# A change to a kernel

A Trainium2 kernel in Tile. Each change is traced through the code before it is run; then its result is given, and at the end why.

## The inputs

From the reference program:

~~~python
kernel_name = 'mk_hybrid_d2_jaxref_r8_948e2f'
~~~

The reference program's inputs, by name, type and shape:

~~~text
L0_attn_a_x: float32 [2, 1024, 128]
L0_attn_a_query_proj: float32 [16, 64, 128]
L0_attn_a_key_proj: float32 [128, 64]
L0_attn_a_value_proj: float32 [128, 64]
L0_attn_a_output_proj: float32 [128, 16, 64]
L0_attn_b_w_q: float32 [16, 64, 128]
L0_attn_b_w_k: float32 [16, 64, 128]
L0_attn_b_w_v: float32 [16, 64, 128]
L0_attn_b_w_o: float32 [128, 1024]
L0_ffn_weight: float32 [128, 128]
L0_ffn_bias: float32 [128]
L1_attn_a_Wq: float32 [128, 16, 64]
L1_attn_a_Wkv_down: float32 [128, 32]
L1_attn_a_Wk_up: float32 [32, 16, 64]
L1_attn_a_Wv_up: float32 [32, 16, 64]
L1_attn_a_Wout: float32 [16, 64, 128]
L1_attn_b_Q_w: float32 [16, 128, 64]
L1_attn_b_Q_b: float32 [16, 64]
L1_attn_b_K_w: float32 [16, 128, 64]
L1_attn_b_K_b: float32 [16, 64]
L1_attn_b_V_w: float32 [16, 128, 64]
L1_attn_b_V_b: float32 [16, 64]
L1_attn_b_O_w: float32 [16, 64, 128]
L1_attn_b_O_b: float32 [128]
L1_ffn_router: float32 [128, 8]
L1_ffn_experts_gate: float32 [8, 128, 64]
L1_ffn_experts_up: float32 [8, 128, 64]
L1_ffn_experts_down: float32 [8, 64, 128]
L1_ffn_shared_gate: float32 [128, 128]
L1_ffn_shared_up: float32 [128, 128]
L1_ffn_shared_down: float32 [128, 128]
~~~

## The kernel

This version passes the check below.

~~~python
from collections import deque
from contextlib import ExitStack
import concourse.bass as bass
import concourse.tile as tile
from concourse import mybir
from concourse.masks import make_identity
from concourse._compat import with_exitstack
F32 = mybir.dt.float32
BF16 = mybir.dt.bfloat16
I32 = mybir.dt.int32
AF = mybir.ActivationFunctionType
ALU = mybir.AluOpType
AX = mybir.AxisListType
PSUM = bass.MemoryType.PSUM
P = 128
B, S, D = 2, 1024, 128
NT = S // P
H, DH = 16, 64
NPAIR = H // 2
QB = 512
NQB = S // QB
TPB = QB // P
AB = 256
NAB = S // AB
TPA = AB // P
NE, DE = 8, 64
LD = 32
MXB = 32
NEG = -float(2.0**100)
SCALE = 1.0 / 8.0
@with_exitstack
def kernel_body(ctx: ExitStack, tc: tile.TileContext, a: dict, out: bass.AP):
    nc = tc.nc
    const = ctx.enter_context(tc.tile_pool(name="const", bufs=1))
    wpool = ctx.enter_context(tc.tile_pool(name="attn_w", bufs=1))
    xpool = ctx.enter_context(tc.tile_pool(name="x", bufs=1))
    lnp = ctx.enter_context(tc.tile_pool(name="ln", bufs=1))
    work = ctx.enter_context(tc.tile_pool(name="work", bufs=2))
    small = ctx.enter_context(tc.tile_pool(name="small", bufs=4))
    qkp = ctx.enter_context(tc.tile_pool(name="qk", bufs=2))
    attp = ctx.enter_context(tc.tile_pool(name="att", bufs=3))
    probp = ctx.enter_context(tc.tile_pool(name="prob", bufs=2))
    probTp = ctx.enter_context(tc.tile_pool(name="probT", bufs=1))
    ps_s = ctx.enter_context(tc.tile_pool(name="ps_s", bufs=2, space=PSUM))
    ps_av = ctx.enter_context(tc.tile_pool(name="ps_av", bufs=1, space=PSUM))
    ps_m = ctx.enter_context(tc.tile_pool(name="ps_m", bufs=3, space=PSUM))
    x_sb = []
    for b in range(B):
        xb = xpool.tile([P, NT, D], F32, tag=f"x{b}", name=f"x{b}")
        for g in range(NT // TPB):
            nc.sync.dma_start(
                out=xb[:, g * TPB : (g + 1) * TPB, :],
                in_=a["x"][b, g * QB : (g + 1) * QB, :].rearrange("(t p) d -> p t d", p=P),
            )
        x_sb.append(xb)
    def load_attn(names):
        w = {}
        for key, src in names.items():
            ap = a[src]
            if key == "wo":
                t = wpool.tile([P, NPAIR, D], F32, tag="wo", name=f"wo_{src}")
                nc.sync.dma_start(out=t, in_=ap.rearrange("(c p) d -> p c d", p=P))
            elif key == "wk2":
                t = wpool.tile([D, 2, DH], F32, tag=key, name=f"{key}_{src}")
                for h in range(2):
                    nc.sync.dma_start(out=t[:, h, :], in_=ap)
            else:
                t = wpool.tile(list(ap.shape), F32, tag=key, name=f"{key}_{src}")
                nc.sync.dma_start(out=t, in_=ap)
            w[key] = t
        return w
    w_names = [
        {"wk2": "l0a_wk", "wv1": "l0a_wv", "wq": "l0a_wq"},
        {"wq": "l0b_wq", "wk": "l0b_wk", "wv": "l0b_wv"},
        None,
        {"wq": "l1b_wq", "wk": "l1b_wk", "wv": "l1b_wv"},
    ]
    wo_names = ["l0a_wo", "l0b_wo", "l1a_wo", "l1b_wo"]
    weights = {0: load_attn(w_names[0])}
    wo = {0: load_attn({"wo": wo_names[0]})["wo"]}
    ident = const.tile([P, P], F32, tag="ident", name="ident")
    make_identity(nc, ident)
    stats = {}
    def norms(b, nm):
        mv = small.tile([P, NT, 2], F32, tag="bmv", name=f"bmv_{nm}", bufs=2)
        va = small.tile([P, NT], F32, tag="lnva", name=f"lnva_{nm}", bufs=2)
        y = small.tile([P, NT], F32, tag="lny", name=f"lny_{nm}", bufs=2)
        t2 = small.tile([P, NT], F32, tag="lnt", name=f"lnt_{nm}", bufs=2)
        stats[nm] = mv, y
        for g in range(NQB):
            st = small.tile([P, TPB, nc.vector.BN_STATS_DIM], F32, tag="bst", name=f"bst_{nm}_{g}")
            for t in range(TPB):
                nc.vector.bn_stats(out=st[:, t, :], in_=x_sb[b][:, g * TPB + t, :])
                nc.vector.bn_aggr(out=mv[:, g * TPB + t, :], in_=st[:, t, :])
                if t % 2:
                    yield
        nc.vector.tensor_scalar(out=va, in0=mv[:, :, 1], scalar1=1e-5, scalar2=None, op0=ALU.add)
        nc.vector.tensor_scalar(
            out=t2.bitcast(I32), in0=va.bitcast(I32), scalar1=1, scalar2=None,
            op0=ALU.arith_shift_right,
        )
        nc.vector.tensor_scalar(
            out=y.bitcast(I32), in0=t2.bitcast(I32), scalar1=-1.0, scalar2=float(0x5F3759DF),
            op0=ALU.mult, op1=ALU.add,
        )
        for _ in range(3):
            nc.gpsimd.tensor_tensor(out=t2, in0=y, in1=y, op=ALU.mult)
            nc.gpsimd.tensor_tensor(out=t2, in0=t2, in1=va, op=ALU.mult)
            nc.gpsimd.tensor_scalar(
                out=t2, in0=t2, scalar1=-0.5, scalar2=1.5, op0=ALU.mult, op1=ALU.add
            )
            nc.gpsimd.tensor_tensor(out=y, in0=y, in1=t2, op=ALU.mult)
            yield
    def normed(b, g, nm):
        mv, y = stats[nm]
        xn = lnp.tile([P, TPB, D], F32, tag="xn", name=f"xn_{nm}_{g}")
        for t in range(TPB):
            n = g * TPB + t
            nc.vector.tensor_scalar(
                out=xn[:, t, :], in0=x_sb[b][:, n, :], scalar1=mv[:, n, 0:1],
                scalar2=y[:, n : n + 1], op0=ALU.subtract, op1=ALU.mult,
            )
        return xn
    def add_bias(b, g, bias):
        xt = group(b, g)
        nc.gpsimd.tensor_tensor(
            out=xt, in0=xt, in1=bias.unsqueeze(1).to_broadcast([P, TPB, D]), op=ALU.add
        )
    def transpose_into(xT, xn, nm):
        pt = ps_m.tile([P, QB], F32, tag="pm", name=f"pt_{nm}")
        for t in range(TPB):
            nc.tensor.transpose(pt[:, t * P : (t + 1) * P], xn[:, t, :], ident)
        nc.scalar.copy(xT, pt)
    def group(b, g):
        return x_sb[b][:, g * TPB : (g + 1) * TPB, :]
    def mx_round(src, n, nm):
        nb = n // MXB
        blk = src.rearrange("p (c k) -> p c k", k=MXB)
        sc = small.tile([P, QB // MXB], F32, tag="mxs", name=f"mxs_{nm}")
        rs = small.tile([P, QB // MXB], F32, tag="mxr", name=f"mxr_{nm}")
        nc.vector.tensor_reduce(
            out=sc[:, :nb], in_=blk, axis=AX.X, op=ALU.max, apply_absolute_value=True
        )
        nc.vector.tensor_scalar(
            out=sc[:, :nb], in0=sc[:, :nb], scalar1=1.0 / 7.5, scalar2=1e-30,
            op0=ALU.mult, op1=ALU.max,
        )
        nc.vector.reciprocal(out=rs[:, :nb], in_=sc[:, :nb])
        yield None
        def tmp(k):
            return work.tile([P, QB], F32, tag="f512", name=f"mx{k}_{nm}", bufs=6)[:, :n]
        y, m, t, r = tmp("y"), tmp("m"), tmp("t"), tmp("r")
        nc.vector.tensor_tensor(
            out=y.rearrange("p (c k) -> p c k", k=MXB), in0=blk,
            in1=rs[:, :nb].unsqueeze(2).to_broadcast([P, nb, MXB]), op=ALU.mult,
        )
        nc.vector.tensor_scalar(
            out=m.bitcast(I32), in0=y.bitcast(I32), scalar1=0x7F800000, scalar2=None,
            op0=ALU.bitwise_and,
        )
        yield None
        nc.vector.tensor_scalar(out=m, in0=m, scalar1=1.0, scalar2=None, op0=ALU.max)
        big = 1.5 * 2.0**20
        nc.vector.scalar_tensor_tensor(out=t, in0=m, scalar=big, in1=y, op0=ALU.mult, op1=ALU.add)
        yield None
        nc.vector.scalar_tensor_tensor(out=r, in0=m, scalar=-big, in1=t, op0=ALU.mult, op1=ALU.add)
        nc.vector.tensor_tensor(out=t, in0=r, in1=y, op=ALU.subtract)
        yield None
        nc.vector.scalar_tensor_tensor(out=t, in0=t, scalar=16.0, in1=m, op0=ALU.mult, op1=ALU.is_ge)
        nc.vector.scalar_tensor_tensor(out=t, in0=t, scalar=0.125, in1=m, op0=ALU.mult, op1=ALU.mult)
        yield None
        nc.vector.tensor_tensor(out=r, in0=r, in1=t, op=ALU.subtract)
        nc.vector.tensor_tensor(
            out=y.rearrange("p (c k) -> p c k", k=MXB), in0=r.rearrange("p (c k) -> p c k", k=MXB),
            in1=sc[:, :nb].unsqueeze(2).to_broadcast([P, nb, MXB]), op=ALU.mult,
        )
        yield y
    ffn_wT = const.tile([P, D], F32, tag="ffn_wT", name="ffn_wT")
    def quantize_weight():
        for wd in mx_round(ffn_w, D, "w"):
            yield
        pw = ps_m.tile([P, QB], F32, tag="pm", name="pw")
        nc.tensor.transpose(pw[:, :D], wd, ident)
        nc.scalar.copy(ffn_wT, pw[:, :D])
        yield
    def dense_group(nm, b, g, last):
        k = f"{nm}{b}{g}"
        xt = group(b, g)
        xn = normed(b, g, f"{nm}{b}")
        add_bias(b, g, ffn_bias)
        yield
        for xd in mx_round(xn.rearrange("p t d -> p (t d)"), QB, k):
            yield
        xT = lnp.tile([P, QB], F32, tag="xTf", name=f"xT_{k}")
        transpose_into(xT, xd.rearrange("p (t d) -> p t d", d=D), k)
        yield
        po = ps_m.tile([P, TPB, D], F32, tag="pm", name=f"po_{k}")
        for t in range(TPB):
            nc.tensor.matmul(
                po[:, t, :], lhsT=xT[:, t * P : (t + 1) * P], rhs=ffn_wT, start=True, stop=True
            )
        nc.vector.tensor_tensor(out=xt, in0=xt, in1=po, op=ALU.add)
        yield
    def moe_group(nm, b, g, last):
        k = f"{nm}{b}{g}"
        xt = group(b, g)
        xT = lnp.tile([P, QB], F32, tag="xTf", name=f"xT_{k}")
        xn = normed(b, g, f"{nm}{b}")
        yield
        transpose_into(xT, xn, k)
        yield
        pr = ps_m.tile([P, TPB, NE], F32, tag="pm", name=f"pr_{k}")
        for t in range(TPB):
            nc.tensor.matmul(
                pr[:, t, :], lhsT=xT[:, t * P : (t + 1) * P], rhs=m_router, start=True, stop=True
            )
        mx = small.tile([P, TPB], F32, tag="rmx", name=f"rmx_{k}")
        nc.vector.tensor_reduce(out=mx, in_=pr, axis=AX.X, op=ALU.max)
        pb = small.tile([P, TPB, NE], F32, tag="rpb", name=f"rpb_{k}")
        nc.vector.tensor_tensor(
            out=pb, in0=pr, in1=mx.unsqueeze(2).to_broadcast([P, TPB, NE]), op=ALU.subtract
        )
        nc.scalar.activation(pb, pb, AF.Exp)
        yield
        sm = small.tile([P, TPB], F32, tag="rsm", name=f"rsm_{k}")
        nc.vector.tensor_reduce(out=sm, in_=pb, axis=AX.X, op=ALU.add)
        nc.vector.reciprocal(out=sm, in_=sm)
        nc.vector.tensor_tensor(
            out=pb, in0=pb, in1=sm.unsqueeze(2).to_broadcast([P, TPB, NE]), op=ALU.mult
        )
        yield
        pe = pb.unsqueeze(3).to_broadcast([P, TPB, NE, NE])
        pj = pb.unsqueeze(2).to_broadcast([P, TPB, NE, NE])
        gt = work.tile([P, TPB, NE, NE], F32, tag="rgt", name=f"rgt_{k}", bufs=1)
        eq = work.tile([P, TPB, NE, NE], F32, tag="req", name=f"req_{k}", bufs=1)
        nc.vector.tensor_tensor(out=gt, in0=pj, in1=pe, op=ALU.is_gt)
        nc.vector.tensor_tensor(out=eq, in0=pj, in1=pe, op=ALU.is_equal)
        nc.vector.tensor_tensor(
            out=eq, in0=eq, in1=lower.unsqueeze(1).to_broadcast([P, TPB, NE, NE]), op=ALU.mult
        )
        yield
        nc.vector.tensor_tensor(out=gt, in0=gt, in1=eq, op=ALU.add)
        rank = small.tile([P, TPB, NE], F32, tag="rrk", name=f"rrk_{k}")
        nc.vector.tensor_reduce(out=rank, in_=gt, axis=AX.X, op=ALU.add)
        coef = small.tile([P, TPB, NE], F32, tag="rcf", name=f"rcf_{k}")
        nc.vector.scalar_tensor_tensor(
            out=coef, in0=rank, scalar=1.5, in1=pb, op0=ALU.is_lt, op1=ALU.mult
        )
        yield
        pc = ps_m.tile([NE, QB], F32, tag="pm", name=f"pc_{k}")
        for t in range(TPB):
            nc.tensor.transpose(pc[:, t * P : (t + 1) * P], coef[:, t, :], ident)
        coefT = work.tile([NE, QB], F32, tag="cfT", name=f"cfT_{k}", bufs=1)
        nc.scalar.copy(coefT, pc)
        yield
        hid = []
        for c in range(NE // 2 + 1):
            wg = m_gate[:, c * P : (c + 1) * P] if c < NE // 2 else m_sgate
            wu = m_up[:, c * P : (c + 1) * P] if c < NE // 2 else m_sup
            gg = ps_m.tile([P, QB], F32, tag="pm", name=f"gg_{k}_{c}")
            nc.tensor.matmul(gg, lhsT=wg, rhs=xT, start=True, stop=True)
            sg = work.tile([P, QB], F32, tag="t512", name=f"sg_{k}_{c}")
            nc.scalar.activation(sg, gg, AF.Tanh, scale=0.5)
            nc.vector.scalar_tensor_tensor(
                out=sg, in0=sg, scalar=1.0, in1=gg, op0=ALU.add, op1=ALU.mult
            )
            yield
            uu = ps_m.tile([P, QB], F32, tag="pm", name=f"uu_{k}_{c}")
            nc.tensor.matmul(uu, lhsT=wu, rhs=xT, start=True, stop=True)
            hc = work.tile([P, QB], F32, tag="f512", name=f"hid_{k}_{c}", bufs=6)
            nc.vector.scalar_tensor_tensor(
                out=hc, in0=sg, scalar=0.5, in1=uu, op0=ALU.mult, op1=ALU.mult
            )
            hid.append(hc)
            if c < NE // 2:
                cb = ps_m.tile([P, QB], F32, tag="pm", name=f"cb_{k}_{c}")
                nc.tensor.matmul(
                    cb, lhsT=sel[:, c].rearrange("e h d -> e (h d)"), rhs=coefT,
                    start=True, stop=True,
                )
                nc.vector.tensor_tensor(out=hc, in0=hc, in1=cb, op=ALU.mult)
            yield
        po = ps_m.tile([P, TPB, D], F32, tag="pm", name=f"po_{k}")
        for t in range(TPB):
            for c in range(NE // 2 + 1):
                nc.tensor.matmul(
                    po[:, t, :], lhsT=hid[c][:, t * P : (t + 1) * P],
                    rhs=m_down[:, c, :] if c < NE // 2 else m_sdown,
                    start=(c == 0), stop=(c == NE // 2),
                )
            if t % 2:
                yield
        nc.vector.tensor_tensor(out=xt, in0=xt, in1=po, op=ALU.add)
        if last:
            nc.sync.dma_start(
                out=out[b, g * QB : (g + 1) * QB, :].rearrange("(t p) d -> p t d", p=P), in_=xt
            )
        yield
    layers = [
        dict(nm="a", causal=False, kind="shared", ffn=dense_group, fnm="f"),
        dict(nm="b", causal=True, kind="full", ffn=dense_group, fnm="g"),
        dict(nm="c", causal=True, kind="latent", ffn=moe_group, fnm="m"),
        dict(nm="d", causal=True, kind="bias", ffn=moe_group, fnm="n"),
    ]
    xTs, kvs, qT, kT, vs = {}, {}, {}, {}, {}
    ROWS = [slice(h * DH, (h + 1) * DH) for h in range(2)]
    QUARTERS = [slice(r * LD, (r + 1) * LD) for r in range(4)]
    def absorb():
        wq = const.tile([D, NPAIR, 2, 2, LD], F32, tag="c_wqk", name="c_wqk")
        for h in range(2):
            ph = ps_m.tile([P, NPAIR, 2, LD], F32, tag="pm", name=f"pwqk_{h}")
            for p in range(NPAIR):
                nc.tensor.matmul(
                    ph[:, p].rearrange("d r c -> d (r c)"), lhsT=c_wqT[ROWS[h], p, :],
                    rhs=c_wkT[ROWS[h], p].rearrange("k r c -> k (r c)"), start=True, stop=True,
                )
            nc.scalar.copy(wq[:, :, h], ph)
            yield
        weights[2] = {"wq": wq.rearrange("d p h r c -> d (p h r c)")}
        wo[2] = const.tile([P, NPAIR, D], F32, tag="c_wvo", name="c_wvo")
        n = NPAIR // 2
        for hf in range(2):
            for h in range(2):
                ph = ps_m.tile([P, n, D], F32, tag="pm", name=f"pwvo_{hf}{h}")
                for p in range(n):
                    nc.tensor.matmul(
                        ph[ROWS[h], p, :],
                        lhsT=c_wvT[ROWS[h], hf * n + p].rearrange("k r c -> k (r c)"),
                        rhs=c_wo[ROWS[h], hf * n + p, :], start=True, stop=True,
                    )
                nc.scalar.copy(wo[2][ROWS[h], hf * n : (hf + 1) * n], ph[ROWS[h]])
                yield
    def start_batch(li, b):
        L, w = layers[li], weights.get(li)
        k = f"{L['nm']}{b}"
        xT = lnp.tile([P, S], F32, tag="xT", name=f"xT_{k}", bufs=2)
        yield from norms(b, k)
        for g in range(NQB):
            xn = normed(b, g, k)
            if L["kind"] == "bias":
                add_bias(b, g, b_o)
            yield
            transpose_into(xT[:, g * QB : (g + 1) * QB], xn, f"{k}_{g}")
            yield
        xTs[li, b] = kvs[li, b] = xT
        if L["kind"] == "latent":
            lT = work.tile([P, S], F32, tag="latT", name=f"latT_{k}", bufs=2)
            for hf in range(NQB):
                pl = ps_m.tile([P, QB], F32, tag="pm", name=f"pl_{k}_{hf}")
                cols = slice(hf * QB, (hf + 1) * QB)
                nc.tensor.matmul(
                    pl, lhsT=wkvd.rearrange("d r c -> d (r c)"), rhs=xT[:, cols],
                    start=True, stop=True,
                )
                nc.scalar.copy(lT[:, cols], pl)
                yield
            lat = work.tile([P, NT, LD], F32, tag="lat", name=f"lat_{k}", bufs=2)
            pl = ps_m.tile([P, NT, LD], F32, tag="pm", name=f"pl_{k}")
            for t in range(NT):
                nc.tensor.matmul(
                    pl[:, t, :], lhsT=xT[:, t * P : (t + 1) * P], rhs=wkvd[:, 0, :],
                    start=True, stop=True,
                )
            nc.scalar.copy(lat, pl)
            yield
            for p in range(NPAIR):
                kT[li, b, p], vs[li, b, p] = lT, lat
        if L["kind"] == "shared":
            kk = qkp.tile([P, S], F32, tag="k", name=f"k_{k}")
            for hf in range(NQB):
                pk = ps_m.tile([P, QB], F32, tag="pm", name=f"pk_{k}_{hf}")
                cols = slice(hf * QB, (hf + 1) * QB)
                nc.tensor.matmul(
                    pk, lhsT=w["wk2"].rearrange("p h d -> p (h d)"), rhs=xT[:, cols],
                    start=True, stop=True,
                )
                nc.scalar.copy(kk[:, cols], pk)
                yield
            v = qkp.tile([P, NT, 2, DH], F32, tag="v", name=f"v_{k}")
            pv = ps_m.tile([P, NT, DH], F32, tag="pm", name=f"pv_{k}")
            for t in range(NT):
                nc.tensor.matmul(
                    pv[:, t, :], lhsT=xT[:, t * P : (t + 1) * P], rhs=w["wv1"],
                    start=True, stop=True,
                )
            nc.scalar.copy(v[:, :, 0, :], pv)
            nc.vector.tensor_copy(v[:, :, 1, :], pv)
            yield
            for p in range(NPAIR):
                kT[li, b, p], vs[li, b, p] = (kk, kk), v
    def exchange(o, i):
        for h in range(2):
            nc.sync.dma_start(out=o[ROWS[h], :], in_=i[ROWS[1 - h], :])
    def project(u):
        li, b, p = u
        L, w = layers[li], weights[li]
        k = f"{L['nm']}{b * NPAIR + p}"
        hd = slice(p * P, (p + 1) * P)
        latent = L["kind"] == "latent"
        q = qkp.tile([P, S], F32, tag="q", name=f"q_{k}")
        qx = None if latent else qkp.tile([P, S], F32, tag="qx", name=f"qx_{k}")
        qT[u] = q, qx
        for hf in range(NQB):
            cols = slice(hf * QB, (hf + 1) * QB)
            pp = ps_m.tile([P, QB], F32, tag="pm", name=f"pq_{k}_{hf}")
            nc.tensor.matmul(
                pp, lhsT=w["wq"][:, hd], rhs=xTs[li, b][:, cols], start=True, stop=True
            )
            if L["kind"] == "bias":
                nc.scalar.activation(
                    q[:, cols], pp, AF.Identity, bias=b_q[:, p : p + 1], scale=SCALE
                )
            else:
                nc.scalar.mul(q[:, cols], pp, SCALE)
            if hf == NQB - 1 and not latent:
                exchange(qx, q)
            yield
        if L["kind"] in ("shared", "latent"):
            return
        kk = qkp.tile([P, S], F32, tag="k", name=f"k_{k}")
        kx = qkp.tile([P, S], F32, tag="kx", name=f"kx_{k}")
        kT[u] = kk, kx
        for hf in range(NQB):
            cols = slice(hf * QB, (hf + 1) * QB)
            pp = ps_m.tile([P, QB], F32, tag="pm", name=f"pk_{k}_{hf}")
            nc.tensor.matmul(
                pp, lhsT=w["wk"][:, hd], rhs=kvs[li, b][:, cols], start=True, stop=True
            )
            if L["kind"] == "bias":
                nc.scalar.activation(kk[:, cols], pp, AF.Identity, bias=b_k[:, p : p + 1])
            else:
                nc.scalar.copy(kk[:, cols], pp)
            if hf == NQB - 1:
                exchange(kx, kk)
            yield
        v = vs[u] = qkp.tile([P, NT, 2, DH], F32, tag="v", name=f"v_{k}")
        for hf in range(NQB):
            pv = ps_m.tile([P, TPB, P], F32, tag="pm", name=f"pv_{k}_{hf}")
            for t in range(TPB):
                kt = hf * TPB + t
                nc.tensor.matmul(
                    pv[:, t, :], lhsT=kvs[li, b][:, kt * P : (kt + 1) * P], rhs=w["wv"][:, hd],
                    start=True, stop=True,
                )
            o = v[:, hf * TPB : (hf + 1) * TPB].rearrange("p t h d -> p t (h d)")
            if hf == 0:
                nc.scalar.copy(o, pv)
            else:
                nc.vector.tensor_copy(o, pv)
            yield
    def tag_of(u):
        li, b, p = u
        return f"{layers[li]['nm']}{b * NPAIR + p}"
    FULL_STEPS = [[qt] for qt in range(NT)]
    CAUSAL_STEPS = [[7], [6, 0], [5, 1], [4, 2], [3]]
    BANKS = {False: [[0, 1], [2, 3]], True: [[3], [0, 2], [1]]}
    probT, pv_of = {}, {}
    def keys(u, qt):
        return qt + 1 if layers[u[0]]["causal"] else NT
    def step_of(u, qts):
        k = f"{tag_of(u)}_{qts[0]}"
        at = {}
        if len(qts) == 2:
            at = {qts[1]: 0, qts[0]: keys(u, qts[1]) * P}
        else:
            at = {qts[0]: QB - min(QB, keys(u, qts[0]) * P // 2)}
        return dict(
            u=u, qts=qts, at=at, k=k, pr=probp.tile([P, 2, S], F32, tag="pr", name=f"pr_{k}")
        )
    def scores(st):
        u, qts, at, k = st["u"], st["qts"], st["at"], st["k"]
        causal, latent = layers[u[0]]["causal"], layers[u[0]]["kind"] == "latent"
        sc = [ps_s.tile([P, 2 * QB], F32, tag="sc", name=f"sc_{k}_{h}") for h in range(2)]
        rows = LD if latent else DH
        un, ov = (unit4, over4) if latent else (unit, over)
        def operands(h, half):
            if latent:
                return QUARTERS[2 * h + half], qT[u][0], kT[u]
            x = 1 if h != half else 0
            return ROWS[half], qT[u][x], kT[u][x]
        def product(h, half, qt, k0, k1, diagonal):
            r, q, kk = operands(h, half)
            yield nc.tensor.matmul(
                sc[h][:, at[qt] + k0 : at[qt] + k1], lhsT=q[r, qt * P : (qt + 1) * P],
                rhs=kk[r, k0:k1], start=True, stop=not diagonal,
            )
            d = at[qt] + qt * P
            for f in range(P // rows if diagonal else 0):
                yield nc.tensor.matmul(
                    sc[h][:, d + f * rows : d + P], lhsT=un[r, f, :], rhs=ov[r, f, f * rows :],
                    start=False, stop=(f == P // rows - 1),
                )
        def lower(h):
            if len(qts) == 2:
                yield from product(h, 0, qts[1], 0, keys(u, qts[1]) * P, True)
            yield from product(h, 0, qts[0], 0, QB - at[qts[0]], False)
        def upper(h):
            mid = QB - at[qts[0]]
            yield from product(h, 1, qts[0], mid, keys(u, qts[0]) * P, causal)
        def in_turn(gens):
            while gens:
                gens = [g for g in gens if next(g, None) is not None]
        if latent:
            in_turn([half(h) for h in range(2) for half in (lower, upper)])
        nmaxs = []
        for h in range(2):
            if not latent:
                in_turn([lower(h), upper(h)])
            nmax = small.tile([P, len(qts)], F32, tag="nmax", name=f"nmax_{k}_{h}")
            for n, qt in enumerate(qts):
                c = slice(at[qt], at[qt] + keys(u, qt) * P)
                nc.vector.tensor_reduce(
                    out=nmax[:, n : n + 1], in_=sc[h][:, c], axis=AX.X, op=ALU.max, negate=True
                )
            nmaxs.append(nmax)
        return sc, nmaxs
    def exponentials(st, h, sc, nmax):
        u, k = st["u"], f"{st['k']}_{h}"
        tot = small.tile([P, len(st["qts"])], F32, tag="tot", name=f"tot_{k}")
        for n, qt in enumerate(st["qts"]):
            c = slice(st["at"][qt], st["at"][qt] + keys(u, qt) * P)
            nc.scalar.activation(
                st["pr"][:, h, c], sc[:, c], AF.Exp, bias=nmax[:, n : n + 1],
                accum_out=tot[:, n : n + 1],
            )
        return st, h, tot
    def normalize(st, h, tot):
        u, pr, k = st["u"], st["pr"], f"{st['k']}_{h}"
        rec = small.tile([P, len(st["qts"])], F32, tag="rec", name=f"rec_{k}")
        nc.vector.reciprocal(out=rec, in_=tot)
        for n, qt in enumerate(st["qts"]):
            c = slice(st["at"][qt], st["at"][qt] + keys(u, qt) * P)
            nc.gpsimd.tensor_scalar(
                out=pr[:, h, c], in0=pr[:, h, c], scalar1=rec[:, n : n + 1], scalar2=1.0,
                op0=ALU.mult, op1=ALU.mult,
            )
    def transposes(st):
        u, pr = st["u"], st["pr"]
        causal = layers[u[0]]["causal"]
        parts = [
            (qt, k0, min(k0 + 2, keys(u, qt)))
            for qt in st["qts"] for k0 in range(0, keys(u, qt), 2)
        ]
        for n, (qt, k0, k1) in enumerate(parts):
            qb, cols = qt // TPA, slice(qt % TPA * P, (qt % TPA + 1) * P)
            if (u, qb) not in probT:
                nk = (qb + 1) * TPA if causal else NT
                full = nk > NT // 2 + 1
                probT[u, qb] = probTp.tile(
                    [P, 2, NT if full else nk, AB], F32, tag="prT" if full else f"prT{nk}",
                    name=f"prT_{tag_of(u)}_{qb}", bufs=2 if full else 1,
                )
            pt = ps_m.tile([P, 2, 2, P], F32, tag="pm", name=f"pp_{tag_of(u)}_{qt}_{k0}")
            for h in range(2):
                for kt in range(k0, k1):
                    c0 = st["at"][qt] + kt * P
                    nc.tensor.transpose(pt[:, h, kt - k0, :], pr[:, h, c0 : c0 + P], ident)
            o, i = probT[u, qb][:, :, k0:k1, cols], pt[:, :, : k1 - k0, :]
            if n % 2:
                nc.scalar.copy(o, i)
            else:
                nc.vector.tensor_copy(o, i)
            yield
    def weigh(u, qb, bank, kt, ends):
        li, b, p = u
        causal = layers[li]["causal"]
        nkt = keys(u, (qb + 1) * TPA - 1)
        n, nb = bank.index(qb), len(bank)
        if kt == 0 and n == 0:
            pv_of[u] = ps_av.tile([P, 2, AB], F32, tag="av", name=f"av_{tag_of(u)}_{qb}")
        av = pv_of[u]
        c0 = max(0, kt - qb * TPA) * P if causal else 0
        pT = probT[u, qb]
        for h in range(2):
            if layers[li]["kind"] == "latent":
                o = av[QUARTERS[2 * h + kt % 2], n]
                if kt == 1 and c0:
                    nc.tensor.matmul(
                        o[:, :c0], lhsT=zeros, rhs=pT[:, h, 0, :c0], start=True, stop=True
                    )
                nc.tensor.matmul(
                    o[:, c0:], lhsT=vs[u][:, kt, :], rhs=pT[:, h, kt, c0:], start=(kt < 2),
                    stop=(kt >= nkt - 2),
                )
            else:
                nc.tensor.matmul(
                    av[ROWS[h], n, c0:], lhsT=vs[u][:, kt, h, :], rhs=pT[:, h, kt, c0:],
                    start=(kt == 0), stop=(kt == nkt - 1),
                )
        if ends:
            o = attp.tile([P, 2, AB], F32, tag="at", name=f"attnT_{tag_of(u)}_{qb}")
            if layers[li]["kind"] == "bias":
                nc.scalar.activation(
                    o[:, :nb], av[:, :nb], AF.Identity, bias=b_v[:, p : p + 1]
                )
            else:
                nc.scalar.copy(o[:, :nb], av[:, :nb])
            outs.append((u, bank, o))
    def out_product(u, bank, attnT):
        li, b, p = u
        nb = len(bank)
        po = ps_m.tile([P, 2, TPA, D], F32, tag="pm", name=f"po_{tag_of(u)}_{bank[0]}")
        for n in range(nb):
            for t in range(TPA):
                nc.tensor.matmul(
                    po[:, n, t, :], lhsT=attnT[:, n, t * P : (t + 1) * P], rhs=wo[li][:, p, :],
                    start=True, stop=True,
                )
        xt = x_sb[b].rearrange("p (n t) d -> p n t d", t=TPA)
        xt = xt[:, bank[0] : bank[-1] + 1 : max(1, bank[-1] - bank[0])]
        nc.vector.tensor_tensor(out=xt, in0=xt, in1=po[:, :nb], op=ALU.add)
        done[li, b] = done.get((li, b), 0) + 1
        if done[li, b] == NPAIR * len(BANKS[layers[li]["causal"]]):
            side.append(between(li, b))
    def between(li, b):
        L = layers[li]
        if b == B - 1 and li in (0, 2):
            wo[li + 1] = load_attn({"wo": wo_names[li + 1]})["wo"]
        yield from norms(b, f"{L['fnm']}{b}")
        for g in range(NQB):
            yield from L["ffn"](L["fnm"], b, g, li == 3)
        if li < 3:
            yield from start_batch(li + 1, b)
    units = [(li, b, p) for li in range(4) for b in range(B) for p in range(NPAIR)]
    steps = []
    for n, u in enumerate(units):
        qtss = CAUSAL_STEPS if layers[u[0]]["causal"] else FULL_STEPS
        steps += [(n, u, qts, i, len(qtss)) for i, qts in enumerate(qtss)]
    def drain(gen):
        for _ in gen:
            pass
    def some(queue, n):
        while n >= 1 and queue:
            try:
                next(queue[0])
                n -= 1
            except StopIteration:
                queue.popleft()
        return n
    side, products, outs, waiting, complete, done = deque(), deque(), deque(), deque(), {}, {}
    def products_of(u, qb):
        causal = layers[u[0]]["causal"]
        bank = next(x for x in BANKS[causal] if qb in x)
        nkt = keys(u, (qb + 1) * TPA - 1)
        return [(u, qb, bank, kt, qb == bank[-1] and kt == nkt - 1) for kt in range(nkt)]
    def weigh_some(n):
        while n and products:
            part = products.popleft()
            weigh(*part)
            n -= 1
            if part[-1]:
                return
    ctx.enter_context(tc.manual_schedule())
    drain(start_batch(0, 0))
    drain(project(units[0]))
    def mask_of(n, nm):
        res = []
        for what, op, fill in (("unit", ALU.not_equal, 1.0), ("over", ALU.is_ge, NEG)):
            t = work.tile([P, P // n, P], F32, tag="f512", name=f"{what}{nm}_f", bufs=6)
            nc.gpsimd.memset(t, 0.0)
            for r in range(0, P, n):
                for f in range(P // n):
                    nc.gpsimd.affine_select(
                        out=t[r : r + n, f, :], in_=t[r : r + n, f, :], pattern=[[-1, P]],
                        compare_op=op, fill=fill, base=f * n, channel_multiplier=1,
                    )
            o = const.tile([P, P // n, P], BF16, tag=f"{what}{nm}", name=f"{what}{nm}")
            nc.vector.tensor_copy(o, t)
            res.append(o)
        return res
    unit, over = mask_of(DH, "")
    unit4, over4 = mask_of(LD, "4")
    zeros = const.tile([P, LD], F32, tag="zeros", name="zeros")
    nc.gpsimd.memset(zeros, 0.0)
    sel = const.tile([NE, NE // 2, 2, DE], F32, tag="sel", name="sel")
    nc.gpsimd.memset(sel, 1.0)
    nc.gpsimd.affine_select(
        out=sel, in_=sel, pattern=[[-2, NE // 2], [-1, 2], [0, DE]], compare_op=ALU.is_equal,
        fill=0.0, base=0, channel_multiplier=1,
    )
    lower = const.tile([P, NE, NE], F32, tag="lower", name="lower")
    nc.gpsimd.memset(lower, 1.0)
    nc.gpsimd.affine_select(
        out=lower, in_=lower, pattern=[[1, NE], [-1, NE]], compare_op=ALU.is_gt,
        fill=0.0, base=0, channel_multiplier=0,
    )
    def load_const(name, shape, src, eng=nc.sync):
        t = const.tile(shape, F32, tag=name, name=name)
        eng.dma_start(out=t, in_=src)
        return t
    ffn_w = load_const("ffn_w", [P, D], a["ffn_w"])
    ffn_bias = load_const("ffn_bias", [P, D], a["ffn_b"].partition_broadcast(P))
    wkvd = const.tile([D, 4, LD], F32, tag="wkvd", name="wkvd")
    for r in range(4):
        nc.sync.dma_start(out=wkvd[:, r, :], in_=a["l1a_wkvd"])
    c_wqT = wpool.tile([P, NPAIR, D], F32, tag="wk", name="c_wqT")
    c_wo = wpool.tile([P, NPAIR, D], F32, tag="wv", name="c_wo")
    for t, src in ((c_wqT, "l1a_wqT"), (c_wo, "l1a_wo")):
        nc.sync.dma_start(out=t, in_=a[src].rearrange("(c p) d -> p c d", p=P))
    c_wkT = const.tile([P, NPAIR, 2, LD], F32, tag="c_wkT", name="c_wkT")
    c_wvT = const.tile([P, NPAIR, 2, LD], F32, tag="c_wvT", name="c_wvT")
    for r in range(2):
        for t, src in ((c_wkT, "l1a_wkT"), (c_wvT, "l1a_wvT")):
            nc.sync.dma_start(out=t[:, :, r, :], in_=a[src].rearrange("(c p) d -> p c d", p=P))
    b_q = load_const("b_q", [P, NPAIR], a["l1b_bq"])
    nc.gpsimd.tensor_scalar(
        out=b_q, in0=b_q, scalar1=SCALE, scalar2=1.0, op0=ALU.mult, op1=ALU.mult
    )
    b_k = load_const("b_k", [P, NPAIR], a["l1b_bk"])
    b_v = load_const("b_v", [P, NPAIR], a["l1b_bv"])
    b_o = load_const("b_o", [P, D], a["l1b_bo"].partition_broadcast(P))
    m_router = load_const("m_router", [D, NE], a["m_router"])
    m_gate = load_const("m_gate", [D, NE * DE], a["m_gate"])
    m_up = load_const("m_up", [D, NE * DE], a["m_up"])
    m_down = load_const("m_down", [P, NE // 2, D], a["m_down"].rearrange("(c p) d -> p c d", p=P))
    m_sgate = load_const("m_sgate", [D, P], a["m_sgate"])
    m_sup = load_const("m_sup", [D, P], a["m_sup"])
    m_sdown = load_const("m_sdown", [P, D], a["m_sdown"])
    side += [quantize_weight(), start_batch(0, 1), absorb()]
    SIDE = [1.1, 1.5, 1.8, 1.8]
    coming, last, share = deque(), -1, 0.0
    for n, u, qts, i, total in [*steps, *[(None, None, None, 0, 1)] * 2]:
        new = None
        if n is not None:
            if n != last:
                last = n
                some(coming, 9)
                if n + 1 < len(units):
                    nu = units[n + 1]
                    if nu[:2] != u[:2]:
                        if nu[0] not in weights:
                            weights[nu[0]] = load_attn(w_names[nu[0]])
                        while nu[:2] not in xTs:
                            some(side, 1)
                    coming.append(project(nu))
                    if layers[nu[0]]["kind"] == "shared":
                        when = [0, 0, 1, 0, 1, 0, 0, 0]
                    elif layers[nu[0]]["kind"] == "latent":
                        when = [1, 0, 1, 0, 0]
                    elif total == NT:
                        when = [0, 1, 1, 0, 1, 1, 1, 1]
                    else:
                        when = [2, 1, 1, 1, 1]
            new = step_of(u, qts)
            sc, nmaxs = scores(new)
            heads = [exponentials(new, h, sc[h], nmaxs[h]) for h in range(2)]
        ready = len(outs)
        weigh_some(4)
        st = waiting.popleft() if waiting else None
        tr = transposes(st) if st else ()
        for part, _ in enumerate(tr):
            if part == 1 and new:
                normalize(*heads[0])
        if new:
            if not st:
                normalize(*heads[0])
            normalize(*heads[1])
            waiting.append(new)
            if coming:
                some(coming, when[i])
        if st:
            for qt in st["qts"]:
                key = st["u"], qt // TPA
                complete[key] = complete.get(key, 0) + 1
                if complete[key] == TPA:
                    products += products_of(*key)
        for _ in range(ready):
            out_product(*outs.popleft())
        share = some(side, min(share + (1.8 if n is None else SIDE[u[0]]), 3.0))
    while products or outs or side:
        weigh_some(4)
        if outs:
            out_product(*outs.popleft())
        some(side, 1)
def _layouts(i):
    dm = D
    return {
        "x": i["L0_attn_a_x"],
        "l0a_wq": i["L0_attn_a_query_proj"].transpose(2, 0, 1).reshape(dm, H * DH),
        "l0a_wk": i["L0_attn_a_key_proj"],
        "l0a_wv": i["L0_attn_a_value_proj"],
        "l0a_wo": i["L0_attn_a_output_proj"].transpose(1, 2, 0).reshape(H * DH, dm),
        "l0b_wq": i["L0_attn_b_w_q"].transpose(2, 0, 1).reshape(dm, H * DH),
        "l0b_wk": i["L0_attn_b_w_k"].transpose(2, 0, 1).reshape(dm, H * DH),
        "l0b_wv": i["L0_attn_b_w_v"].transpose(2, 0, 1).reshape(dm, H * DH),
        "l0b_wo": i["L0_attn_b_w_o"].transpose(1, 0),
        "ffn_w": i["L0_ffn_weight"],
        "ffn_b": i["L0_ffn_bias"],
        "l1a_wqT": i["L1_attn_a_Wq"].reshape(dm, H * DH).transpose(1, 0),
        "l1a_wkvd": i["L1_attn_a_Wkv_down"],
        "l1a_wkT": i["L1_attn_a_Wk_up"].reshape(LD, H * DH).transpose(1, 0),
        "l1a_wvT": i["L1_attn_a_Wv_up"].reshape(LD, H * DH).transpose(1, 0),
        "l1a_wo": i["L1_attn_a_Wout"].reshape(H * DH, dm),
        "l1b_wq": i["L1_attn_b_Q_w"].transpose(1, 0, 2).reshape(dm, H * DH),
        "l1b_wk": i["L1_attn_b_K_w"].transpose(1, 0, 2).reshape(dm, H * DH),
        "l1b_wv": i["L1_attn_b_V_w"].transpose(1, 0, 2).reshape(dm, H * DH),
        "l1b_wo": i["L1_attn_b_O_w"].reshape(H * DH, dm),
        "l1b_bq": i["L1_attn_b_Q_b"].reshape(NPAIR, P).transpose(1, 0),
        "l1b_bk": i["L1_attn_b_K_b"].reshape(NPAIR, P).transpose(1, 0),
        "l1b_bv": i["L1_attn_b_V_b"].reshape(NPAIR, P).transpose(1, 0),
        "l1b_bo": i["L1_attn_b_O_b"],
        "m_router": i["L1_ffn_router"],
        "m_gate": i["L1_ffn_experts_gate"].transpose(1, 0, 2).reshape(dm, NE * DE),
        "m_up": i["L1_ffn_experts_up"].transpose(1, 0, 2).reshape(dm, NE * DE),
        "m_down": i["L1_ffn_experts_down"].reshape(NE * DE, dm),
        "m_sgate": i["L1_ffn_shared_gate"],
        "m_sup": i["L1_ffn_shared_up"],
        "m_sdown": i["L1_ffn_shared_down"],
    }
def kernel(**inputs):
    import numpy as _np
    import concourse.bacc as _bacc
    import concourse.tile as _tile
    from concourse import mybir as _mybir
    from concourse.bass_utils import run_bass_kernel_spmd as _run
    nc = _bacc.Bacc("TRN2", target_bir_lowering=False, num_devices=1)
    arrays, aps = {}, {}
    for name, v in _layouts({n: _np.asarray(v) for n, v in inputs.items()}).items():
        v = _np.ascontiguousarray(v)
        arrays[f"in_{name}"] = v
        aps[name] = nc.dram_tensor(
            f"in_{name}", v.shape, _mybir.dt.from_np(v.dtype), kind="ExternalInput"
        ).ap()
    out = nc.dram_tensor("out_0", (B, S, D), _mybir.dt.float32, kind="ExternalOutput").ap()
    with _tile.TileContext(nc) as tc:
        kernel_body(tc, aps, out)
    r = _run(nc, [arrays], core_ids=[0])
    return r.results[0]["out_0"]
~~~

## The check

Each version is built for the chip and then run in the instruction-level simulator with its race detector on. The run must end, and the outputs must be finite and agree with the reference within bounds. A version can fail by a data race, a semaphore race, a deadlock, NaN or inf, wrong values, a read of memory that it has not written, or a refusal by the build. The simulator fills memory that was never written with NaN and refuses most reads of bytes that still belong to an earlier tile. Tile gives a tile its slot at its first write; tiles of one tag take their slots in the order in which the code first writes them, while other ready work may be reordered; a deadlock over slots is found when the kernel is built.

## Change 1, to the kernel above

~~~diff
--- before.py
+++ after.py
@@ -81,7 +81,7 @@
     ident = const.tile([P, P], F32, tag="ident", name="ident")
     make_identity(nc, ident)
     stats = {}
-    def norms(b, nm):
+    def norms(b, nm, eng=nc.gpsimd):
         mv = small.tile([P, NT, 2], F32, tag="bmv", name=f"bmv_{nm}", bufs=2)
         va = small.tile([P, NT], F32, tag="lnva", name=f"lnva_{nm}", bufs=2)
         y = small.tile([P, NT], F32, tag="lny", name=f"lny_{nm}", bufs=2)
@@ -104,12 +104,12 @@
             op0=ALU.mult, op1=ALU.add,
         )
         for _ in range(3):
-            nc.gpsimd.tensor_tensor(out=t2, in0=y, in1=y, op=ALU.mult)
-            nc.gpsimd.tensor_tensor(out=t2, in0=t2, in1=va, op=ALU.mult)
-            nc.gpsimd.tensor_scalar(
+            eng.tensor_tensor(out=t2, in0=y, in1=y, op=ALU.mult)
+            eng.tensor_tensor(out=t2, in0=t2, in1=va, op=ALU.mult)
+            eng.tensor_scalar(
                 out=t2, in0=t2, scalar1=-0.5, scalar2=1.5, op0=ALU.mult, op1=ALU.add
             )
-            nc.gpsimd.tensor_tensor(out=y, in0=y, in1=t2, op=ALU.mult)
+            eng.tensor_tensor(out=y, in0=y, in1=t2, op=ALU.mult)
             yield
     def normed(b, g, nm):
         mv, y = stats[nm]
@@ -201,10 +201,18 @@
             )
         nc.vector.tensor_tensor(out=xt, in0=xt, in1=po, op=ALU.add)
         yield
-    def moe_group(nm, b, g, last):
+    def moe_group(nm, b, g, last, eng=nc.gpsimd, other=False):
         k = f"{nm}{b}{g}"
         xt = group(b, g)
-        xT = lnp.tile([P, QB], F32, tag="xTf", name=f"xT_{k}")
+        if other:
+            xT = qkp.tile([P, S], F32, tag="qx", name=f"xT_{k}")[:, :QB]
+            hids = [
+                probp.tile([P, 2, S], F32, tag="pr", name=f"hid_{k}_{n}").rearrange(
+                    "p h (c q) -> p (h c) q", q=QB
+                ) for n in range(2)
+            ]
+        else:
+            xT = lnp.tile([P, QB], F32, tag="xTf", name=f"xT_{k}")
         xn = normed(b, g, f"{nm}{b}")
         yield
         transpose_into(xT, xn, k)
@@ -247,10 +255,20 @@
             out=coef, in0=rank, scalar=1.5, in1=pb, op0=ALU.is_lt, op1=ALU.mult
         )
         yield
-        pc = ps_m.tile([NE, QB], F32, tag="pm", name=f"pc_{k}")
+        c3 = small.tile([P, TPB, 3, NE], BF16, tag="rc3", name=f"rc3_{k}", bufs=2)
+        for n in range(3):
+            eng.tensor_scalar(
+                out=c3[:, :, n, :], in0=coef, scalar1=1.0, scalar2=None, op0=ALU.mult
+            )
+            if n < 2:
+                eng.tensor_tensor(out=coef, in0=coef, in1=c3[:, :, n, :], op=ALU.subtract)
+        yield
+        pc = ps_m.tile([3 * NE, QB], BF16, tag="pm", name=f"pc_{k}")
         for t in range(TPB):
-            nc.tensor.transpose(pc[:, t * P : (t + 1) * P], coef[:, t, :], ident)
-        coefT = work.tile([NE, QB], F32, tag="cfT", name=f"cfT_{k}", bufs=1)
+            nc.tensor.transpose(
+                pc[:, t * P : (t + 1) * P], c3[:, t].rearrange("p n e -> p (n e)"), ident_b
+            )
+        coefT = work.tile([3 * NE, QB], BF16, tag="cfT", name=f"cfT_{k}", bufs=2)
         nc.scalar.copy(coefT, pc)
         yield
         hid = []
@@ -267,7 +285,10 @@
             yield
             uu = ps_m.tile([P, QB], F32, tag="pm", name=f"uu_{k}_{c}")
             nc.tensor.matmul(uu, lhsT=wu, rhs=xT, start=True, stop=True)
-            hc = work.tile([P, QB], F32, tag="f512", name=f"hid_{k}_{c}", bufs=6)
+            if other:
+                hc = hids[c // 4][:, c % 4, :]
+            else:
+                hc = work.tile([P, QB], F32, tag="f512", name=f"hid_{k}_{c}", bufs=6)
             nc.vector.scalar_tensor_tensor(
                 out=hc, in0=sg, scalar=0.5, in1=uu, op0=ALU.mult, op1=ALU.mult
             )
@@ -537,6 +558,7 @@
     def transposes(st):
         u, pr = st["u"], st["pr"]
         causal = layers[u[0]]["causal"]
+        by_act = (2, 4) if layers[u[0]]["kind"] == "latent" else (1, 3)
         parts = [
             (qt, k0, min(k0 + 2, keys(u, qt)))
             for qt in st["qts"] for k0 in range(0, keys(u, qt), 2)
@@ -556,7 +578,7 @@
                     c0 = st["at"][qt] + kt * P
                     nc.tensor.transpose(pt[:, h, kt - k0, :], pr[:, h, c0 : c0 + P], ident)
             o, i = probT[u, qb][:, :, k0:k1, cols], pt[:, :, : k1 - k0, :]
-            if n % 2:
+            if n in by_act:
                 nc.scalar.copy(o, i)
             else:
                 nc.vector.tensor_copy(o, i)
@@ -616,6 +638,15 @@
         L = layers[li]
         if b == B - 1 and li in (0, 2):
             wo[li + 1] = load_attn({"wo": wo_names[li + 1]})["wo"]
+        if li == 3 and b == B - 1:
+            yield from norms(b, f"{L['fnm']}{b}", nc.vector)
+            gens = [
+                L["ffn"](L["fnm"], b, g, True, eng=nc.vector, other=g == 1) for g in range(NQB)
+            ]
+            while gens:
+                gens = [g for g in gens if next(g, 1) is None]
+                yield
+            return
         yield from norms(b, f"{L['fnm']}{b}")
         for g in range(NQB):
             yield from L["ffn"](L["fnm"], b, g, li == 3)
@@ -670,14 +701,17 @@
         return res
     unit, over = mask_of(DH, "")
     unit4, over4 = mask_of(LD, "4")
+    ident_b = const.tile([P, P], BF16, tag="ident_b", name="ident_b")
+    nc.vector.tensor_copy(ident_b, ident)
     zeros = const.tile([P, LD], F32, tag="zeros", name="zeros")
     nc.gpsimd.memset(zeros, 0.0)
-    sel = const.tile([NE, NE // 2, 2, DE], F32, tag="sel", name="sel")
-    nc.gpsimd.memset(sel, 1.0)
-    nc.gpsimd.affine_select(
-        out=sel, in_=sel, pattern=[[-2, NE // 2], [-1, 2], [0, DE]], compare_op=ALU.is_equal,
-        fill=0.0, base=0, channel_multiplier=1,
-    )
+    sel = const.tile([3 * NE, NE // 2, 2, DE], BF16, tag="sel", name="sel")
+    nc.gpsimd.memset(sel, 0.0)
+    for n in range(3):
+        nc.gpsimd.affine_select(
+            out=sel, in_=sel, pattern=[[-2, NE // 2], [-1, 2], [0, DE]],
+            compare_op=ALU.not_equal, fill=1.0, base=-n * NE, channel_multiplier=1,
+        )
     lower = const.tile([P, NE, NE], F32, tag="lower", name="lower")
     nc.gpsimd.memset(lower, 1.0)
     nc.gpsimd.affine_select(
@@ -746,6 +780,14 @@
             heads = [exponentials(new, h, sc[h], nmaxs[h]) for h in range(2)]
         ready = len(outs)
         weigh_some(4)
+        def others():
+            if new and coming:
+                some(coming, when[i])
+            for _ in range(ready):
+                out_product(*outs.popleft())
+        early = new and layers[u[0]]["kind"] == "latent"
+        if early:
+            others()
         st = waiting.popleft() if waiting else None
         tr = transposes(st) if st else ()
         for part, _ in enumerate(tr):
@@ -756,16 +798,14 @@
                 normalize(*heads[0])
             normalize(*heads[1])
             waiting.append(new)
-            if coming:
-                some(coming, when[i])
+        if not early:
+            others()
         if st:
             for qt in st["qts"]:
                 key = st["u"], qt // TPA
                 complete[key] = complete.get(key, 0) + 1
                 if complete[key] == TPA:
                     products += products_of(*key)
-        for _ in range(ready):
-            out_product(*outs.popleft())
         share = some(side, min(share + (1.8 if n is None else SIDE[u[0]]), 3.0))
     while products or outs or side:
         weigh_some(4)
~~~

### Trace

1. The diff, hunk by hunk.
- `norms` gains `eng`; its Newton steps on `t2` and `y` run on that engine.
- `moe_group` gains `eng` and `other`. With `other`, `xT` comes from tag "qx" and the hidden tiles from two "pr" tiles.
- `coef` is split into three BF16 terms in `c3`, tag "rc3", 2 slots. `pc` becomes BF16 [24, 512], and `coefT` becomes BF16 with 2 slots.
- `hc` picks its storage by `other`.
- `transposes` selects the ACT evacuations by `by_act`.
- `between(3, 1)` runs both MoE groups in lockstep, with `eng=nc.vector`.
- `ident_b` is new; `sel` becomes BF16 with 24 partitions.
- `others()` moves `project` and `out_product` ahead of the transposes in latent steps.

2. Newton steps on VectorE. The operands `t2`, `y` and `va` are fp32 SBUF tiles starting at partition 0. They were written by the preceding `nc.vector.tensor_scalar` lines, and Tile generates the semaphores. Both inputs start in one quadrant, so the two-quadrant hang in the Trainium skill's VectorE page does not arise.

3. Does the split keep the value? Trip n=0 writes `c3[:, :, 0, :]` as bf16(coef), then `coef` becomes the remainder. Trip n=1 repeats this, and n=2 stores the last remainder with no subtraction. Three 8-bit significands cover fp32's 24 bits to within rounding, and the matmul sums them in fp32. All of `c3` is written (3 × 8 = 24 columns per t) before `c3[:, t]` is read. GpSimd touches only SBUF here.

4. The BF16 transpose: `c3[:, t]` is [128, 24] and `ident_b` is BF16, so the output is [24, 128] BF16 in `pc`. The PSUM page of the Trainium skill says a 2-byte transpose writes pairs as 4-byte words, each element landing correctly on aligned runs of even length. The offsets are t × 256 bytes with 128 elements each, so every pair is aligned. `nc.scalar.copy(coefT, pc)` only reads BF16 from PSUM. The tile takes 1 KiB, inside one bank.

5. `sel`: the memset gives 0, then the select keeps the input where p − 8n − 2c − h is nonzero and fills 1.0 elsewhere. For n=0, p=3 marks c=1, h=1; for n=2, p=23 gives 23−16=7, so c=3, h=1. Each pass preserves earlier ones because `in_=sel`. The matmul has K=24 on both operands, M=128, N=512, both BF16. `ident_b` is written after `make_identity` and before any MoE generator advances.

6. Space: `sel` falls from 2048 to 1024 bytes per partition. `cfT` stays at 2048 (2 × 1024). `rc3` adds 2 × 192 and `ident_b` adds 256, before padding. Growth is nil or slight.

7. `hids`: a "pr" tile is [128, 2, 1024]; `"p h (c q) -> p (h c) q"` with q=512 has strides 1024 and 512, which merge to [128, 4, 512]. c=0..3 use tile 0 and c=4 uses tile 1, row 0. Every `hid[c]` read in the down product was written in full. `xT` is the first 512 columns of a "qx" tile, filled by `nc.scalar.copy(xT, pt)`.

8. Can "qx" or "pr" still be held? `between(3, 1)` is appended when `done[li, b]` reaches 8 × 3 = 24, after the last `out_product`. Every scores read of `qx` and every transpose of `pr` has been issued by then, so their releases do not depend on the new writes.

9. Lockstep trips. `next(g, 1) is None` keeps a generator at a yield and drops it at its end. Round one writes `xn` of g=0, then `xn` of g=1, while "xn" has one slot. The second write needs g=0's transposes, which are on PE and depend only on the first `xn`, `ident` and a "pm" bank. That dependency is acyclic.

10. The rank round is the sharper case. g=0 writes `gt` and `eq` and yields; g=1 writes its own `gt` before g=0's `out=gt, in0=gt, in1=eq` and the rank reduction appear in code. "rgt" and "req" have `bufs=1`, and all of this is on VectorE. If VectorE were held strictly to code order, g=1's write would wait for a release behind itself.

11. Does code order bind there? The stated rule fixes the order of first writes within a tag and lets other ready work be reordered. g=0's add and reduction are not first writes of "rgt" or "req"; `rank` is a first write of "rrk", with four slots, and g=0 is first. They read only tiles already written, so they can go ahead and free both slots. The dependency graph has no cycle. What `tc.manual_schedule()` restricts is not printed, so this remains the main exposure.

12. Other lockstep holdings: "t512" has two slots and one `sg` live per group. "f512" holds five g=0 hidden tiles out of six slots. "cfT" and "rc3" have two slots for two groups. "pm" holds at most two `po` tiles, leaving one bank when the second starts. `gg`, `uu` and `cb` are consumed within their segments. The other small tags of `moe_group` have four slots each.

13. `others()`: `ready` is taken before `weigh_some(4)`, and exactly that many leave from the left, as before. In a latent step, `project` writes `q` of unit n+1 into the slot of unit n−1, whose score matmuls were issued earlier. When `new` is None, `early` is falsy, and `others()` runs once with `project` skipped.

14. `by_act`: a five-part step has n=0..4, and each part is evacuated by exactly one engine. Each `pt` is 2 KiB, one bank, and Tile orders its reader against the PE.

15. Weighing: data flow, dtypes and shapes hold. The riskiest access is g=1's first write of `gt` into the single "rgt" slot. It is closed by g=0's `nc.vector.tensor_tensor(out=gt, in0=gt, in1=eq, op=ALU.add)` and the rank reduction being ready work that may precede it. The forecast is a pass; a build-time slot deadlock is the leading alternative if the manual schedule forbids that movement.

Verdict before the run: it passes the check (chance of passing: 62 in 100).

### Result

The version deadlocked.

~~~text
DeadlockException: Deadlock detected!
Tile rgt_n11_27712 (needed by I-27714, InstTensorTensor from kernel.py::244) is waiting for a slot of tag 'rgt' of pool 'work' (bufs=1); all of that tag's slots are held by rgt_n10_27707.
If the tiles on a line above must be live at the same time, raise bufs= for their tag or give some of them another tag.
  line 865, in kernel: with _tile.TileContext(nc) as tc:
~~~

## Trying a fix

Step 10 found it: `rgt_n11_27712`, group 1's `gt`, needs the single "rgt" slot that `rgt_n10_27707`, group 0's `gt`, holds across a yield; I-27714 stands ahead of that tile's readers. Tag "req" has the same slip. Dropping that yield ends both lifetimes within one segment.

~~~diff
--- before.py
+++ after.py
@@ -247,5 +247,4 @@
             out=eq, in0=eq, in1=lower.unsqueeze(1).to_broadcast([P, TPB, NE, NE]), op=ALU.mult
         )
-        yield
         nc.vector.tensor_tensor(out=gt, in0=gt, in1=eq, op=ALU.add)
         rank = small.tile([P, TPB, NE], F32, tag="rrk", name=f"rrk_{k}")
~~~

Group 0 now issues its add and rank reduction before group 1 first writes `gt` or `eq`, so both single slots are free in code order. No space is added. The shorter generator shifts how side work interleaves in every MoE group, yet no tile's lifetime grows. A later fault in the tail, such as the BF16 coefficient path, could still be hidden, because the build stopped here. A pass is likely. Chance of passing: 88 in 100.

The patched version passed the check.

The pass confirms that without that yield neither "rgt" nor "req" is held when the other group first writes it; the patched version was not run on a chip. The patch cures the fault and keeps the lockstep. It gives up one hand-over point in every MoE group, those run one after the other included. `bufs=2` on both tags would be another place to mend, at 2 KiB more per partition.

## Why change 1 failed

Under `tc.manual_schedule()` a VectorE write that waits for a slot also holds back the VectorE lines behind it, so a release that rests on those lines never comes. That order is inferred from the result; the slot count is in the code. Before the change `yield from L["ffn"]` finished the first group before the second began, so one slot sufficed.

On a chip. The build stops while the instructions are being ordered, so no program exists and nothing reaches a chip.

The trace in hindsight. Step 10 found the exact pair and the condition. Step 11 then closed it wrongly: "They read only tiles already written, so they can go ahead and free both slots." It assumed that VectorE work may be moved past a blocked first write, although `ctx.enter_context(tc.manual_schedule())` is printed and step 11 itself left its meaning open. "The dependency graph has no cycle" also left out the engine's issue order, which supplies the missing edge.

The contrast with step 9 would have shown it. There the release of "xn" comes from transposes on PE, so a stalled VectorE does not hold them back, and the patched version passes with "xn" left at one slot. For `gt` both the waiter and the releasers are `nc.vector` lines. Step 15 repeated the error when it said that the write to `gt` "is closed by" those readers, and so ranked this deadlock only as the leading alternative.

To carry over. When two generators that ran one after the other are interleaved under `tc.manual_schedule()`, check each tag of which the two together can hold more live tiles than its `bufs`: if the uses that would free a slot come after the waiting first write on the same engine, or depend on work that does, the build can deadlock over the slot.
